# Attention output stage: the fold of the four PV row groups, the softmax denominator and the normalisation, moved from a selector matmul to transposes plus a VectorE sum

A Trainium2 kernel in raw Bass, reviewed for correctness before it was run.

## The reference

~~~python
import numpy as np
import jax
import jax.numpy as jnp
def _softmax(x, axis=-1):
    return jax.nn.softmax(x, axis=axis)
def _gelu(x):
    return jax.nn.gelu(x, approximate=True)
def _silu(x):
    return jax.nn.silu(x)
def _sigmoid(x):
    return jax.nn.sigmoid(x)
def _layernorm(x, axis=-1, eps=1e-05):
    m = jnp.mean(x, axis=axis, keepdims=True)
    v = jnp.var(x, axis=axis, keepdims=True)
    return (x - m) / jnp.sqrt(v + eps)
def _scatter_add(tgt, idx, src, axis=0):
    return tgt.at[idx].add(src)
def _segment_sum(src, seg, n):
    return jax.ops.segment_sum(src, seg, n)
kernel_name = 'mk_adaln_d1_jaxref_r4_58890e'
def setup_inputs(seed: int=0):
    np.random.seed(seed)
    _w = jnp.asarray
    def _L0_attn_setup():
        import jax, jax.numpy as jnp
        import numpy as np
        B, T, EMB, HEADS = (4, 512, 256, 16)
        CHUNK = EMB // HEADS
        key = jax.random.key(seed)
        kx, kq, kk, kv, ku = jax.random.split(key, 5)
        s = CHUNK ** (-0.5)
        return {'x': jax.random.normal(kx, (B, T, EMB), jnp.float32), 'Wq': jax.random.normal(kq, (CHUNK, CHUNK), jnp.float32) * s, 'Wk': jax.random.normal(kk, (CHUNK, CHUNK), jnp.float32) * s, 'Wv': jax.random.normal(kv, (CHUNK, CHUNK), jnp.float32) * s, 'Wu': jax.random.normal(ku, (EMB, EMB), jnp.float32) * EMB ** (-0.5), 'bu': jnp.zeros((EMB,), jnp.float32)}
    _L0_attn_in = _L0_attn_setup()
    def _L0_ffn_setup():
        import jax, jax.numpy as jnp
        import numpy as np
        E = 16
        K = 4
        NG = 4
        TG = 2
        SCALE = 2.5
        NORM_TOPK = True
        H = 256
        I = 128
        SH_I = I * 2
        B, S = (2, 512)
        key = jax.random.key(seed)
        ks = jax.random.split(key, 9)
        def w(k, shape, fan_in):
            return jax.random.normal(k, shape, jnp.float32) * (1.0 / np.sqrt(fan_in))
        return {'hidden_states': jax.random.normal(ks[0], (B, S, H), jnp.float32), 'gate_w': w(ks[1], (E, H), H), 'gate_bias': jnp.zeros((E,), jnp.float32), 'Wg': w(ks[2], (E, I, H), H), 'Wu': w(ks[3], (E, I, H), H), 'Wd': w(ks[4], (E, H, I), I), 'Ws_g': w(ks[5], (SH_I, H), H), 'Ws_u': w(ks[6], (SH_I, H), H), 'Ws_d': w(ks[7], (H, SH_I), SH_I)}
    _L0_ffn_in = _L0_ffn_setup()
    _L0_c = _w((lambda *s: np.random.randn(*s).astype(np.float32) * 0.05)(1, 256))
    _L0_wmod = _w((lambda *s: np.random.randn(*s).astype(np.float32) * 0.05)(256, 6 * 256) * 256 ** (-0.5))
    _d = {'L0_attn_x': _L0_attn_in['x'], 'L0_attn_Wq': _L0_attn_in['Wq'], 'L0_attn_Wk': _L0_attn_in['Wk'], 'L0_attn_Wv': _L0_attn_in['Wv'], 'L0_attn_Wu': _L0_attn_in['Wu'], 'L0_attn_bu': _L0_attn_in['bu'], 'L0_ffn_gate_w': _L0_ffn_in['gate_w'], 'L0_ffn_gate_bias': _L0_ffn_in['gate_bias'], 'L0_ffn_Wg': _L0_ffn_in['Wg'], 'L0_ffn_Wu': _L0_ffn_in['Wu'], 'L0_ffn_Wd': _L0_ffn_in['Wd'], 'L0_ffn_Ws_g': _L0_ffn_in['Ws_g'], 'L0_ffn_Ws_u': _L0_ffn_in['Ws_u'], 'L0_ffn_Ws_d': _L0_ffn_in['Ws_d'], 'L0_c': _L0_c, 'L0_wmod': _L0_wmod}
    _x0 = _d['L0_attn_x']
    _d['L0_attn_x'] = jax.random.normal(jax.random.fold_in(jax.random.key(seed), 1), (1, 4096, 256), dtype=_x0.dtype)
    del _x0
    return _d
def reference(L0_attn_x, L0_attn_Wq, L0_attn_Wk, L0_attn_Wv, L0_attn_Wu, L0_attn_bu, L0_ffn_gate_w, L0_ffn_gate_bias, L0_ffn_Wg, L0_ffn_Wu, L0_ffn_Wd, L0_ffn_Ws_g, L0_ffn_Ws_u, L0_ffn_Ws_d, L0_c, L0_wmod):
    def _L0_attn_ref(x, Wq, Wk, Wv, Wu, bu):
        import jax, jax.numpy as jnp
        import numpy as np
        B, T, EMB, HEADS = (4, 512, 256, 16)
        CHUNK = EMB // HEADS
        b, t, d = x.shape
        h = HEADS
        c = d // h
        xh = x.reshape(b, t, h, c)
        scale = d ** (-0.25)
        q = jnp.einsum('bthc,oc->btho', xh, Wq) * scale
        k = jnp.einsum('bthc,oc->btho', xh, Wk) * scale
        v = jnp.einsum('bthc,oc->btho', xh, Wv)
        scores = jnp.einsum('bihc,bjhc->bhij', q, k)
        i = jnp.arange(t)[:, None]
        j = jnp.arange(t)[None, :]
        scores = jnp.where(j > i, -jnp.inf, scores)
        attn = jax.nn.softmax(scores, axis=-1)
        y = jnp.einsum('bhij,bjhc->bihc', attn, v).reshape(b, t, d)
        return y @ Wu.T + bu
    def _L0_ffn_ref(hidden_states, gate_w, gate_bias, Wg, Wu, Wd, Ws_g, Ws_u, Ws_d):
        import jax, jax.numpy as jnp
        import numpy as np
        E = 16
        K = 4
        NG = 4
        TG = 2
        SCALE = 2.5
        NORM_TOPK = True
        H = 256
        I = 128
        SH_I = I * 2
        B, S = (2, 512)
        x = hidden_states
        b, s, h = x.shape
        n = b * s
        xf = x.reshape(n, h)
        logits = xf @ gate_w.T
        scores = jax.nn.sigmoid(logits)
        sfc = scores + gate_bias
        epg = E // NG
        grp = sfc.reshape(n, NG, epg)
        g_scores = jax.lax.top_k(grp, 2)[0].sum(-1)
        _, gidx = jax.lax.top_k(g_scores, TG)
        gmask = jax.nn.one_hot(gidx, NG, dtype=sfc.dtype).sum(1)
        emask = jnp.repeat(gmask, epg, axis=1)
        masked = jnp.where(emask > 0, sfc, -jnp.inf)
        _, topk_idx = jax.lax.top_k(masked, K)
        topk_w = jnp.take_along_axis(scores, topk_idx, axis=1)
        if K > 1 and NORM_TOPK:
            topk_w = topk_w / (topk_w.sum(-1, keepdims=True) + 1e-20)
        topk_w = topk_w * SCALE
        cw = (jax.nn.one_hot(topk_idx, E, dtype=topk_w.dtype) * topk_w[..., None]).sum(1)
        hg = jnp.einsum('nh,eih->nei', xf, Wg)
        hu = jnp.einsum('nh,eih->nei', xf, Wu)
        act = jax.nn.silu(hg) * hu
        y = jnp.einsum('nei,ne,ehi->nh', act, cw, Wd)
        shared = jax.nn.silu(xf @ Ws_g.T) * (xf @ Ws_u.T) @ Ws_d.T
        y = y + shared
        return (x + y.reshape(b, s, h)).astype(hidden_states.dtype)
    x = L0_attn_x
    mod = (_silu(L0_c) @ L0_wmod).reshape(L0_c.shape[0], 6, 1, -1)
    sa, ca, ga, sb, cb, gb = (mod[:, 0], mod[:, 1], mod[:, 2], mod[:, 3], mod[:, 4], mod[:, 5])
    ga = (2 * (ga >= 0) - 1) * jnp.maximum(jnp.abs(ga), 0.25)
    gb = (2 * (gb >= 0) - 1) * jnp.maximum(jnp.abs(gb), 0.25)
    h = _layernorm(x, axis=-1) * (1 + ca) + sa
    x = x + ga * _L0_attn_ref(h, L0_attn_Wq, L0_attn_Wk, L0_attn_Wv, L0_attn_Wu, L0_attn_bu)
    h = _layernorm(x, axis=-1) * (1 + cb) + sb
    x = x + gb * _L0_ffn_ref(h, L0_ffn_gate_w, L0_ffn_gate_bias, L0_ffn_Wg, L0_ffn_Wu, L0_ffn_Wd, L0_ffn_Ws_g, L0_ffn_Ws_u, L0_ffn_Ws_d)
    return x
_drawn_inputs = setup_inputs
def setup_inputs(seed=0):
    import zlib
    import numpy as np
    out = dict(_drawn_inputs(seed))
    spreads = {'L0_attn_bu': (0.0, 0.1), 'L0_ffn_gate_bias': (0.0, 0.1)}
    factors = {}
    for name, (base, spread) in spreads.items():
        noise = np.random.default_rng([zlib.crc32(name.encode()), seed]).standard_normal(out[name].shape)
        drawn = base * np.exp(spread * noise) if base else spread * noise
        out[name] = jnp.asarray(drawn.astype(out[name].dtype))
    for name, factor in factors.items():
        out[name] = (out[name] * factor).astype(out[name].dtype)
    return out
~~~

## The kernel before

This version passed the check below.

Parts that the change does not touch are left out, as marked.

~~~python
from contextlib import ExitStack
import concourse.bass as bass
from concourse import mybir
F32 = mybir.dt.float32
F32R = mybir.dt.float32r
BF16 = mybir.dt.bfloat16
ALU = mybir.AluOpType
ACT = mybir.ActivationFunctionType
AX_X = mybir.AxisListType.X
P = 128
T = 4096
D = 256
H = 16
C = D // H
NS = D // P
NT = T // P
BW = 512
NB = T // BW
TPB = BW // P
EPS = 1e-5
MASKED = -1e30
FLOOR = 0.25
HPAD = H + 1
QPARTS = (0, 0, 0, 1, 1, 2)
KPARTS = (0, 1, 2, 0, 1, 0)
ROWS = C * len(QPARTS)
SROWS = ROWS + 2
E = 16
TOPK = 4
NG = 4
TG = 2
RSCALE = 2.5
I = 128
U = E + 2
WU = 2 * NS * I + D
LEAD = 5
SW = 1
S_SLOTS = 3
ST_SLOTS = 3
M_SLOTS = 4
def prepare(nc, t, d):
    with ExitStack() as ctx:
        def sb(name, shape, dt):
            return ctx.enter_context(nc.sbuf_tensor(name, shape, dt))
        def sem(name):
            return ctx.enter_context(nc.semaphore(name))
        QKR = 4
# ... lines 48 to 67 left out
        tp = [ctx.enter_context(nc.psum_tensor(f"tp{i}", [P, BW], F32)) for i in range(2)]
        qk = [ctx.enter_context(nc.psum_tensor(f"qk{i}", [P, BW], F32)) for i in range(QKR)]
        modp = ctx.enter_context(nc.psum_tensor("modp", [P, BW], F32))
# ... lines 71 to 79 left out
        GT = NT // 4
        chunks = [(b, s, w) for b in range(NB) for s in range(NS) for w in range(2)]
        with nc.Block() as block:
            @block.sync
            def _(sp):
                xv = d["x"].rearrange("a (n p) c -> p (a n) c", p=P)
                sp.dma_start(ccol[:, :], d["c"].rearrange("a (s p) -> p (a s)", p=P),
                             allow_slow_non_contiguous=True).then_inc(s_c, 16)
                sp.dma_start(wmod[:, :, :], d["wmod"].rearrange("(s p) n -> p s n", p=P)).then_inc(s_wm, 16)
                for g in range(4):
# ... lines 90 to 94 left out
                for c, (b, s, w) in enumerate(chunks):
                    sp.wait_ge(s_p3, c + 1)
                    dst = d["ks" if w else "qs"][:, s * P:(s + 1) * P, b * BW:(b + 1) * BW]
                    sp.dma_start(dst.rearrange("k p n -> p k n"), parts[:, c % QKR, :, :]).then_inc(s_store[c % QKR], 16)
                for i in range(QKR):
# ... lines 100 to 102 left out
            def _(pool):
# ... lines 104 to 109 left out
                pool.memset(half[:, :], -0.5).then_inc(s_const, 1)
                link(pool.memset(t["identf"][:, :], 0.0))
                link(pool.affine_select(out=t["identf"][:, :], in_=t["identf"][:, :], compare_op=ALU.not_equal,
                                        fill=1.0, base=0, pattern=[[-1, P]], channel_multiplier=1))
                link(pool.memset(onb[:, :, :], 1.0))
# ... lines 115 to 126 left out
                for i in range(2):
                    link(pool.memset(t["vpad"][i][:, :, C:32], 0.0))
                    link(pool.memset(t["vpad"][i][:, :, C:C + 1], 1.0))
                    link(pool.memset(t["kst"][i][ROWS:P, :], 1.0))
                    link(pool.memset(t["qst"][i][ROWS:P, :], 0.0))
                pool.memset(half[:, :], -0.5).then_inc(s_const, 1)
                pool.wait_ge(s_const, 2)
                def power(g):
                    pool.wait_ge(s_ve, g + 1)
                    c0, c1 = g * GT, (g + 1) * GT
                    pool.tensor_tensor(rstd[:, c0:c1], ve[:, c0:c1], half[:, c0:c1], ALU.pow).then_inc(s_rstd, 1)
                power(0)
                power(1)
                for c, (b, s, w) in enumerate(chunks):
                    pool.wait_ge(s_p2, c + 1)
                    i = c % QKR
                    pool.tensor_tensor(parts[:, i, 2, :], rest[:, i, :], parts[:, i, 1, :],
                                       ALU.subtract).then_inc(s_p3, 1)
                    if c % 4 == 3 and b % 2 == 0 and b // 2 + 2 < 4:
                        power(b // 2 + 2)
            @block.vector
            def _(dve):
                n = [0]
                def link(ins):
                    n[0] += 1
                    ins.then_inc(s_dve, 1)
                    dve.wait_ge(s_dve, n[0])
                dve.wait_ge(s_const, 2)
                link(dve.tensor_copy(t["identb"][:, :], t["identf"][:, :]))
                link(dve.tensor_tensor(t["sel"][:, :], t["identf"][:, 0:32], t["identf"][:, 32:64], ALU.add))
                link(dve.tensor_tensor(t["sel"][:, :], t["sel"][:, :], t["identf"][:, 64:96], ALU.add))
                link(dve.tensor_tensor(t["sel"][:, :], t["sel"][:, :], t["identf"][:, 96:128], ALU.add))
                dve.wait_ge(s_wr, 16 * 3 * P // C)
                scale = float(D) ** -0.25
                for w in range(3):
                    ins = dve.scalar_tensor_tensor(
                        out=wbd[:, w, :].rearrange("p (h o) -> p h o", o=C), in0=onb[:, :, :],
                        scalar=scale if w < 2 else 1.0, in1=wrep[:, w, :].unsqueeze(1).broadcast_to([P, P // C, C]),
                        op0=ALU.mult, op1=ALU.mult)
                ins.then_inc(s_wbd, 1)
                def modulation():
                    dve.wait_ge(s_modp, 1)
                    link(dve.tensor_copy(t["mod"][:, :], modp[:, 0:12]))
                    for j in (1, 4):
                        dve.tensor_scalar(t["mod"][:, 2 * j:2 * j + 2], t["mod"][:, 2 * j:2 * j + 2],
                                          1.0, None, ALU.add).then_inc(s_mod, 1)
                def gates():
                    floor_gate(t["mod"][:, 10:12], gbt)
                    link(dve.tensor_copy(t["gb"][:, :], gbt[:, 0, :]))
                    link(dve.tensor_copy(gtmp[:, 0, :], modp[0:1, 16:16 + D]))
                    floor_gate(gtmp[:, 0, :], gtmp)
                    link(dve.tensor_copy(grow[:, 0:D], gtmp[:, 0, :]))
                    dve.wait_ge(s_bu, 16)
                    dve.tensor_tensor(grow[:, D:2 * D], gtmp[:, 0, :], burow[:, :], ALU.mult).then_inc(s_mod, 1)
                def floor_gate(src, b):
                    link(dve.tensor_scalar(b[:, 1, :], src, -1.0, None, ALU.mult))
                    link(dve.tensor_tensor(b[:, 1, :], b[:, 1, :], src, ALU.max))
                    link(dve.tensor_scalar(b[:, 2, :], src, 0.0, 2.0, ALU.is_ge, ALU.mult))
                    link(dve.tensor_scalar(b[:, 2, :], b[:, 2, :], -1.0, None, ALU.add))
                    link(dve.tensor_scalar(b[:, 1, :], b[:, 1, :], FLOOR, None, ALU.max))
                    link(dve.tensor_tensor(b[:, 0, :], b[:, 1, :], b[:, 2, :], ALU.mult))
                def statistics(g):
# ... lines 189 to 196 left out
                    dve.tensor_scalar(ve[:, ts[0]:ts[-1] + 1], mv[:, ts[0]:ts[-1] + 1, 1], EPS, None,
                                      ALU.add).then_inc(s_ve, 1)
                def normalised(b):
                    dve.wait_ge(s_rstd, b // 2 + 1)
# ... lines 201 to 257 left out
            def _(pe):
# ... lines 259 to 270 left out
                def turn(b):
                    pe.wait_ge(s_xn, TPB * (b + 1))
                    for s in range(NS):
                        if b:
                            pe.wait_ge(s_hT, NS * (b - 1) + s + 1)
                        for i in range(TPB):
                            ins = pe.transpose(tp[s][:, i * P:(i + 1) * P],
                                               xn[:, b % 2, i, s * P:(s + 1) * P], t["identf"][:, :])
                        ins.then_inc(s_tp, 1)
                turn(0)
                for c, (b, s, w) in enumerate(chunks):
# ... lines 282 to 287 left out
                    pe.matmul(qk[c % QKR][:, :], wbd[:, w, :], hT[:, b, s, :],
                              start=True, stop=True).then_inc(s_qk, 1)
                pe.wait_ge(s_mod, 3)
                pe.matmul(modp[:, :], ones1[:, :], grow[:, :], start=True, stop=True).then_inc(s_bc, 1)
PV_LAG, YO_LAG, MT_LAG = 6, 5, 9
UNITS = [(slot, j, k) for slot in (0, 1) for j in range(NB) for k in range(TPB * (j + 1))]
NU = len(UNITS)
WRAP = 12
# ... lines 296 to 302 left out
def schedule():
# ... lines 304 to 328 left out
    for s in range(NU + WRAP):
# ... lines 330 to 336 left out
        slot, j, k = UNITS[s % NU]
        early = [e for _, e in later if k == 0 and e == ("MT", (slot, j))]
        events += early
        later = [(at, e) for at, e in later if e not in early]
        events.append(("ST", (s, slot, j, k)))
        if k == TPB * NB - 1:
# ... lines 343 to 359 left out
class Ledger:
    def __init__(self, eng, sems):
        self.eng, self.sems = eng, sems
        self.n, self.seen, self.base = {}, {}, {}
    def raised(self, name, by=1):
        self.n[name] = self.n.get(name, 0) + by
        return self.n[name]
    def wait(self, name, mark=None):
        mark = self.n.get(name, 0) if mark is None else mark
        if mark > self.seen.get(name, 0):
            self.seen[name] = mark
            self.eng.wait_ge(self.sems[name], mark - self.base.get(name, 0))
    def settle(self):
        self.eng.drain()
        for name in sorted(self.seen):
            by = self.seen[name] - self.base.get(name, 0)
            if by:
                self.eng.nop().then_inc(self.sems[name], -by)
            self.base[name] = self.seen[name]
    def ahead(self):
        return {name: n - self.base.get(name, 0) for name, n in self.n.items()}
def attend(nc, t, d):
    with ExitStack() as ctx:
        def sb(name, shape, dt):
            return ctx.enter_context(nc.sbuf_tensor(name, shape, dt))
        NP = 8
        prob = sb("prob", [P, NP, BW], F32)
        mx = sb("mx", [P, M_SLOTS, TPB, NB // SW], F32)
        mq = sb("mq", [P, M_SLOTS, TPB], F32)
        nm = sb("nm", [P, M_SLOTS, TPB], F32)
        mt = sb("mt", [P, M_SLOTS, TPB, 2], BF16)
        od = sb("od", [P, 2, BW], F32)
        rl = sb("rl", [P, 2, TPB], F32)
        tok = sb("tok", [1, 2], F32)
        S = [ctx.enter_context(nc.psum_tensor(f"S{i}", [P, SW * BW], F32)) for i in range(S_SLOTS)]
        ST = [ctx.enter_context(nc.psum_tensor(f"ST{i}", [P, BW], F32)) for i in range(ST_SLOTS)]
        O = ctx.enter_context(nc.psum_tensor("O", [P, BW], F32))
        M = ctx.enter_context(nc.psum_tensor("M", [P, BW], F32))
        names = ("s_full", "s_read", "s_last_read", "st_full", "exp_done", "pv_done", "od_done", "m_full",
                 "m_split", "mt_full", "m_copied", "y_full", "y_done", "v_full", "dve_chain", "pool_chain",
                 "heads_free", "stack0", "stack1", "y_chain")
        q = {n: ctx.enter_context(nc.semaphore("at_" + n)) for n in names}
        s_vp, s_vc = ctx.enter_context(nc.semaphore("vp_full")), ctx.enter_context(nc.semaphore("v_copied"))
        qst, kst, vpad = t["qst"], t["kst"], t["vpad"]
        prologue, turn = schedule()
        def run(eng, section, over=()):
            def part(events, h):
                section(events, led, h)
                for name in over:
                    led.wait(name)
                led.settle()
            led = Ledger(eng, q)
            part(prologue, 0)
            before = led.ahead()
            with eng.Fori(0, H // 2) as pair:
                part(turn, pair * 2)
            after = led.ahead()
            assert all(after[k] == before.get(k, 0) for k in after), (before, after)
        LOADED = 16 * (len(QPARTS) + len(KPARTS))
        def load(sp, slot, head):
            row = head * C
            for name, st, parts in (("qs", qst[slot], QPARTS), ("ks", kst[slot], KPARTS)):
# ... lines 422 to 424 left out
        with nc.Block() as block:
# ... lines 426 to 437 left out
            def _(pe):
                read = []
                mrow = {}
                def section(events, led, _):
# ... lines 442 to 444 left out
                    for kind, e in events:
                        if kind == "S":
# ... lines 447 to 450 left out
                            if n >= S_SLOTS:
                                led.wait(*read[n - S_SLOTS])
                            src = "s_last_read" if last else "s_read"
                            read.append((src, led.raised(src)))
                            qc = (TPB * j + r) * P
                            for a in range(k0, k1, BW):
                                b = min(a + BW, k1)
                                diag = b == qc + P
                                ins = pe.matmul(S[n % S_SLOTS][:, a - k0:b - k0], qst[slot][0:ROWS, qc:qc + P],
                                                kst[slot][0:ROWS, a:b], start=True, stop=not diag)
                                if diag:
                                    ins = pe.matmul(S[n % S_SLOTS][:, b - P - k0:b - k0], t["identb"][:, :],
                                                    t["maskq"][:, :], start=False, stop=True)
                            ins.then_inc(q["s_full"], 1)
                        elif kind == "VP":
                            if e >= ST_SLOTS:
                                pe.wait_ge(s_vc, e - ST_SLOTS + 1)
                            for i in range(2):
                                n = 2 * e + i
                                for s in range(NS):
                                    ins = pe.matmul(ST[e % ST_SLOTS][:, i * D + s * P:i * D + (s + 1) * P],
                                                    t["h2"][:, n // TPB, s, n % TPB * P:(n % TPB + 1) * P],
                                                    t["wbd"][:, 2, :], start=True, stop=True)
                            ins.then_inc(s_vp, 1)
                        elif kind == "MT":
# ... lines 476 to 480 left out
                            for i in range(TPB):
                                ins = pe.matmul(M[ROWS:SROWS, i * P:(i + 1) * P], mt[:, j % M_SLOTS, i, :],
                                                t["identb"][:, :], start=True, stop=True)
                            ins.then_inc(q["m_split"], 1)
                            mrow[e] = led.raised("m_copied")
                        elif kind == "ST":
# ... lines 487 to 495 left out
                            ins = pe.matmul(ST[s % ST_SLOTS][:, c0:BW], kst[slot][0:SROWS, k * P:(k + 1) * P],
                                            qst[slot][0:SROWS, q0 + c0:q0 + BW], start=True, stop=not diag)
                            if diag:
                                ins = pe.matmul(ST[s % ST_SLOTS][:, c0:c0 + P], t["identb"][:, :],
                                                t["maskk"][:, :], start=False, stop=True)
                            ins.then_inc(q["st_full"], 1)
                            led.raised("exp_done")
                        elif kind == "PV":
                            g, slot, j, G = e
                            if G == 0:
                                led.wait("od_done")
                                if j == 0:
                                    led.raised("v_full")
                                    led.wait("v_full")
                            led.wait("exp_done", TPB * (g + 1))
                            for r in range(TPB):
                                k = TPB * G + r
                                c0 = r * P if G == j else 0
                                row = 32 * r if j else 0
                                ins = pe.matmul(O[row:row + 32, c0:BW], vpad[slot][:, k, :],
                                                prob[:, (TPB * g + r) % NP, c0:BW],
                                                start=(G == 0 if j else r == 0),
                                                stop=(G == j if j else r == 3), tile_position=(0, row),
                                                skip_group_check=True)
                            ins.then_inc(q["pv_done"], 1)
                            if G == j:
                                led.raised("od_done")
                        elif kind == "YO":
                            slot, j = e
                            led.wait("od_done")
                            led.wait("m_copied")
                            led.wait("y_done")
                            rows = P if j else 32
                            for i in range(TPB):
                                ins = pe.matmul(M[:, 32 * i:32 * i + 32], od[0:rows, j % 2, i * P:(i + 1) * P],
                                                t["sel"][0:rows, :], start=True, stop=True)
                            ins.then_inc(q["y_full"], 1)
                            led.raised("y_done")
                run(pe, section, over=("m_copied", "y_done"))
            @block.scalar
            def _(act):
                def vcopy(slot, head):
                    act.activation(vpad[slot][:, :, 0:C], t["v"][:, :, bass.ds(head * C, C)],
                                   ACT.Copy).then_inc(q["v_full"], 1)
                def section(events, led, h):
                    for kind, e in events:
                        if kind == "VP":
                            act.wait_ge(s_vp, e + 1)
                            act.activation(t["v"][:, 2 * e:2 * e + 2, 0:D],
                                           ST[e % ST_SLOTS][:, :].rearrange("p (a n) -> p a n", a=2),
                                           ACT.Copy).then_inc(s_vc, 1)
                        elif kind == "MT":
                            slot, j = e
                            led.raised("m_split")
                            led.wait("m_split")
                            act.activation(qst[slot][ROWS:SROWS, j * BW:(j + 1) * BW], M[ROWS:SROWS, :],
                                           ACT.Copy).then_inc(q["m_copied"], 1)
                        elif kind == "ST":
                            s, slot, j, k = e
                            led.raised("st_full")
                            led.wait("st_full")
                            if s % TPB == 0:
                                led.wait("pv_done", (s - NP) // TPB + 1)
                            c0 = max(0, k - TPB * j) * P
                            act.activation(prob[:, s % NP, c0:BW], ST[s % ST_SLOTS][:, c0:BW],
# ... lines 561 to 563 left out
                        elif kind == "OD":
                            slot, j = e
                            led.wait("pv_done")
                            rows = P if j else 32
                            act.activation(od[0:rows, j % 2, :], O[0:rows, :], ACT.Copy).then_inc(q["od_done"], 1)
                        elif kind == "V":
                            if events is prologue:
                                act.wait_ge(s_vc, NT // 2)
                                vcopy(0, 0)
                            else:
                                vcopy(e, h + (1 if e else 2))
                        elif kind == "FREE":
                            act.activation(tok[:, 0:1], t["mod"][0:1, 0:1], ACT.Copy).then_inc(q["heads_free"], 1)
                run(act, section)
            @block.vector
            def _(dve):
                def section(events, led, h):
                    for kind, e in events:
                        if kind == "S":
                            n, (slot, j, r, c, k0, k1), last = e
                            led.raised("s_full")
                            led.wait("s_full")
                            ins = dve.tensor_reduce(mx[:, j % M_SLOTS, r, c:c + 1], S[n % S_SLOTS][:, 0:k1 - k0],
                                                    AX_X, ALU.max)
                            if not last:
                                ins.then_inc(q["s_read"], 1)
                                continue
                            ins.then_inc(q["dve_chain"], 1)
                            led.raised("dve_chain")
                            led.wait("dve_chain")
                            dve.tensor_reduce(mq[:, j % M_SLOTS, :], mx[:, j % M_SLOTS, :, 0:c + 1], AX_X,
                                              ALU.max).then_inc(q["m_full"], 1)
                        elif kind == "YO":
                            slot, j = e
                            led.raised("y_full")
                            led.wait("y_full")
                            y = M[:, 0:32 * TPB].rearrange("p (a c) -> p a c", c=32)
                            dve.reciprocal(rl[:, j % 2, :], y[:, :, C]).then_inc(q["y_chain"], 1)
                            led.raised("y_chain")
                            led.wait("y_chain")
                            dve.tensor_tensor(
                                t["y"][:, TPB * j:TPB * j + TPB, bass.ds((h + slot) * C, C)], y[:, :, 0:C],
                                rl[:, j % 2, :].unsqueeze(2).broadcast_to([P, TPB, C]),
                                ALU.mult).then_inc(q["y_done"], 1)
                run(dve, section)
            @block.gpsimd
            def _(pool):
                def section(events, led, h):
                    for kind, e in events:
                        if kind == "X":
                            x = t["x"][:, bass.ds(h * 2 + e, 1), :].rearrange("p a n -> p (a n)")
                            pool.tensor_tensor(x, x, t["gab"][:, D:2 * D], ALU.add)
                        elif kind == "S" and e[2]:
                            j = e[1][1] % M_SLOTS
                            led.raised("m_full")
                            led.wait("m_full")
                            pool.tensor_scalar(nm[:, j, :], mq[:, j, :], -1.0, None,
                                               ALU.mult).then_inc(q["s_last_read"], 1)
                            pool.tensor_scalar(mt[:, j, :, 0], mq[:, j, :], -1.0, None,
                                               ALU.mult).then_inc(q["pool_chain"], 1)
                            led.raised("pool_chain")
                            led.wait("pool_chain")
                            pool.tensor_tensor(mt[:, j, :, 1], nm[:, j, :], mt[:, j, :, 0],
                                               ALU.subtract).then_inc(q["mt_full"], 1)
                run(pool, section)
def project(nc, t, d):
    with ExitStack() as ctx:
        def sb(name, shape, dt):
            return ctx.enter_context(nc.sbuf_tensor(name, shape, dt))
        def sem(name):
            return ctx.enter_context(nc.semaphore(name))
        WR = 3
        QT = 2 * TPB
# ... lines 637 to 658 left out
        tpy = [ctx.enter_context(nc.psum_tensor(f"tpy{i}", [P, BW], F32)) for i in range(2)]
        pj = [ctx.enter_context(nc.psum_tensor(f"pj{i}", [P, BW], F32)) for i in range(2)]
        tpx = [ctx.enter_context(nc.psum_tensor(f"tpx{i}", [P, BW], F32)) for i in range(2)]
        gl = [ctx.enter_context(nc.psum_tensor(f"gl{i}", [P, 2, P], F32)) for i in range(2)]
# ... lines 663 to 669 left out
        STEPS = NB + 5
        with nc.Block() as block:
# ... lines 672 to 737 left out
            def _(dve):
# ... lines 739 to 746 left out
                def residual(b):
                    for i in range(2):
                        dve.wait_ge(s_pj, 2 * b + i + 1)
                        x = t["x"][:, TPB * b + 2 * i:TPB * b + 2 * i + 2, :]
                        dve.tensor_tensor(x, x, pj[i][:, :].rearrange("p (a n) -> p a n", a=2),
                                          ALU.add).then_inc(s_x1r, 1)
                    dve.wait_ge(s_x1r, 2 * b + 2)
                    for i in range(TPB):
# ... lines 755 to 758 left out
                    link(ins)
                    dve.tensor_scalar(ve[:, b % 2, :], mv[:, b % 2, :, 1], EPS, None, ALU.add).then_inc(s_ve, 1)
                def normalised(b):
                    dve.wait_ge(s_rstd, b + 1)
# ... lines 763 to 767 left out
                def router(g):
# ... lines 769 to 771 left out
                    link(dve.tensor_tensor(sfc[:, :, :], score, bias[:, :].unsqueeze(1).broadcast_to([P, QT, E]),
                                           ALU.add))
                    g4 = sfc[:, :, :].rearrange("p t (g k) -> p t g k", k=E // NG)
                    pairs = [(a, b) for a in range(4) for b in range(a + 1, 4)]
                    for m, (a, b) in enumerate(pairs):
                        dst = gtmp if m else gs
                        link(dve.tensor_tensor(dst[:, :, :], g4[:, :, :, a], g4[:, :, :, b], ALU.add))
                        if m:
                            link(dve.tensor_tensor(gs[:, :, :], gs[:, :, :], gtmp[:, :, :], ALU.max))
# ... lines 781 to 783 left out
                    for k in range(1, NG):
                        n = NG - k
                        link(dve.tensor_tensor(gtmp[:, :, 0:n], gs[:, :, 0:n], gs[:, :, k:NG], ALU.is_ge))
                        link(dve.tensor_tensor(grank[:, :, k:NG], grank[:, :, k:NG], gtmp[:, :, 0:n], ALU.add))
                        link(dve.tensor_tensor(grank[:, :, 0:n], grank[:, :, 0:n], gtmp[:, :, 0:n], ALU.subtract))
                    link(dve.tensor_scalar(gtmp[:, :, :], grank[:, :, :], float(TG) - 0.5, None, ALU.is_lt))
                    keep = gtmp[:, :, :].unsqueeze(3).broadcast_to([P, QT, NG, E // NG])
                    link(dve.tensor_tensor(g4, g4, keep, ALU.mult))
                    link(dve.tensor_scalar(gtmp[:, :, :], gtmp[:, :, :], -1.0, -MASKED, ALU.add, ALU.mult))
                    link(dve.tensor_tensor(g4, g4, keep, ALU.add))
                    for i in range(QT):
                        ins = dve.max(top[:, i, :], sfc[:, i, :])
# ... lines 796 to 801 left out
                    link(dve.tensor_tensor(score, score, left[:, :, :], ALU.mult))
                    link(dve.tensor_reduce(wsum[:, :], score, AX_X, ALU.add))
                    link(dve.tensor_scalar(wsum[:, :], wsum[:, :], 1e-20, None, ALU.add))
                    link(dve.reciprocal(wsum[:, :], wsum[:, :]))
                    link(dve.tensor_scalar(wsum[:, :], wsum[:, :], RSCALE, None, ALU.mult))
                    dve.tensor_tensor(cwe[:, g, :].rearrange("p (e a) -> p a e", e=E), score,
# ... lines 808 to 816 left out
            def _(pe):
                def turn(b):
                    for s in range(NS):
                        if b >= 1:
                            pe.wait_ge(s_yT, NS * (b - 1) + s + 1)
                        for i in range(TPB):
                            ins = pe.transpose(tpy[s][:, i * P:(i + 1) * P],
                                               t["y"][:, TPB * b + i, s * P:(s + 1) * P], t["identf"][:, :])
                        ins.then_inc(s_tpy, 1)
                def proj(b):
# ... lines 827 to 836 left out
                def normed(b):
                    pe.wait_ge(s_xn, TPB * (b + 1))
                    for s in range(NS):
                        if b >= 1:
                            pe.wait_ge(s_h2, NS * (b - 1) + s + 1)
                        for i in range(TPB):
                            ins = pe.transpose(tpx[s][:, i * P:(i + 1) * P], xn[:, b % 2, i, s * P:(s + 1) * P],
                                               t["identf"][:, :])
                        ins.then_inc(s_tpx, 1)
                def logits(b):
# ... lines 847 to 857 left out
                def weights(g):
                    pe.wait_ge(s_cw, g + 1)
                    pe.transpose(gl[g % 2][:, 1, :], cwe[:, g, :], t["identf"][:, :]).then_inc(s_tpc, 1)
                for k in range(STEPS):
                    if k < NB:
# ... lines 863 to 874 left out
def experts(nc, t, d):
    with ExitStack() as ctx:
        def sb(name, shape, dt):
            return ctx.enter_context(nc.sbuf_tensor(name, shape, dt))
        whi, wlo, h2 = t["whi"], t["wlo"], t["h2"]
        HC = E // 4
# ... lines 881 to 889 left out
        hg = [ctx.enter_context(nc.psum_tensor(f"hg{i}", [P, BW], F32)) for i in range(2)]
        hu = [ctx.enter_context(nc.psum_tensor(f"hu{i}", [P, BW], F32)) for i in range(2)]
        ya = [ctx.enter_context(nc.psum_tensor(f"ya{i}", [P, NS, BW], F32)) for i in range(2)]
# ... lines 893 to 895 left out
        q = {n: ctx.enter_context(nc.semaphore("ex_" + n)) for n in names}
# ... lines 897 to 904 left out
        NQ = len(seq)
        with nc.Block() as block:
# ... lines 907 to 943 left out
            def _(pe):
# ... lines 945 to 967 left out
                def back(p):
                    pe.wait_ge(q["z_full"], 2 * p + 2)
                    out = ya[p][:, :, :].rearrange("p s (i n) -> p (s i) n", n=D)
                    for i in range(TPB):
                        for s in range(NS):
                            ins = pe.transpose(out[:, i, s * P:(s + 1) * P], z[:, s, i * P:(i + 1) * P],
                                               t["identf"][:, :])
                    ins.then_inc(q["zt_full"], 1)
                with pe.Fori(0, NB // 2):
# ... lines 977 to 1011 left out
            def _(dve):
                with dve.Fori(0, NB // 2) as pair:
                    b = pair * 2
                    chain = [0]
                    def summed(p):
                        dve.wait_ge(q["y_full"], p + 1)
                        for s in range(NS):
                            dve.tensor_tensor(z[:, s, :], ya[p][:, s, :],
                                              h2[:, bass.ds(b + p, 1), s, :].rearrange("p a n -> p (a n)"), ALU.add).then_inc(q["z_add"], 1)
                    def result(p):
                        dve.wait_ge(q["zt_full"], p + 1)
                        dve.wait_ge(q[f"x1_in{p}"], 16)
                        dve.tensor_tensor(x1[:, p, :], x1[:, p, :], ya[p][:, :, :].rearrange("p s n -> p (s n)"),
                                          ALU.add).then_inc(q["out_full"], 1)
                    for n in range(NQ):
                        p, u = seq[n]
                        dve.wait_ge(q["silu"], n + 1)
                        if u < E:
# ... lines 1030 to 1035 left out
                            dve.tensor_tensor(pr[:, n % 2, :], sg[:, n % 2, :], cwb[:, u % (2 * HC), :],
                                              ALU.mult).then_inc(q["pr_full"], 1)
                        else:
                            dve.tensor_tensor(pr[:, n % 2, :], sg[:, n % 2, :], hu[n % 2][:, :],
                                              ALU.mult).then_inc(q["pr_full"], 1)
                        dve.wait_ge(q["ahi_done"], n + 1)
                        dve.tensor_tensor(alo[:, n % 2, :], pr[:, n % 2, :], ahi[:, n % 2, :],
                                          ALU.subtract).then_inc(q["act_full"], 1)
                        if n == U:
                            summed(0)
                        if n == U + 4:
                            result(0)
                    summed(1)
                    result(1)
                    settle(dve, (("silu", NQ), ("dve_chain", chain[0]), ("ahi_done", NQ), ("y_full", 2),
                                 ("zt_full", 2), ("cw_in0", 64), ("cw_in1", 64), ("x1_in0", 16), ("x1_in1", 16)))
def build(nc, d):
    with ExitStack() as ctx:
        def sb(c, name, shape, dt):
            return c.enter_context(nc.sbuf_tensor(name, shape, dt))
        t = {}
        t["identf"] = sb(ctx, "identf", [P, P], F32)
        t["mod"] = sb(ctx, "mod", [P, 12], F32)
        t["gb"] = sb(ctx, "gb", [P, NS], F32)
        t["h2"] = sb(ctx, "h2", [P, NB, NS, BW], F32)
        t["y"] = t["h2"][:, :, :, :].rearrange("p b s n -> p (b s n)").rearrange("p (i n) -> p i n", n=D)
        with ExitStack() as mid:
            t["gab"] = sb(mid, "gab", [P, 2 * D], F32)
            t["x"] = sb(mid, "xres", [P, NT, D], F32)
            with ExitStack() as early:
                t["identb"] = sb(early, "identb", [P, P], BF16)
                t["maskq"] = sb(early, "maskq", [P, P], BF16)
                t["maskk"] = sb(early, "maskk", [P, P], BF16)
                t["sel"] = sb(early, "sel", [P, 32], F32)
                t["wbd"] = sb(early, "wbd", [P, 3, P], F32)
                t["v"] = sb(early, "v", [P, NT, HPAD * C], F32)
                t["vpad"] = [sb(early, f"vpad{i}", [P, NT, 32], F32) for i in range(2)]
                t["qst"] = [sb(early, f"qst{i}", [P, T], BF16) for i in range(2)]
                t["kst"] = [sb(early, f"kst{i}", [P, T], BF16) for i in range(2)]
                prepare(nc, t, d)
                attend(nc, t, d)
            for name in ("whi", "wlo"):
                t[name] = ctx.enter_context(nc.sbuf_tensor(name, [P, U, WU], F32R, side="right"))
            project(nc, t, d)
        experts(nc, t, d)
_OUT = ((1, T, D), "float32")
def kernel(**inputs):
    import numpy as _np
    import concourse.bacc as _bacc
    from concourse.bass_utils import run_bass_kernel_spmd as _run
    a = {k: _np.asarray(v) for k, v in inputs.items()}
    def units(w, s):
        both = _np.concatenate([w, s.reshape(2, I, D)], axis=0)
        return both.transpose(0, 2, 1).reshape(U, NS, P, I).transpose(0, 2, 1, 3).reshape(U, P, NS * I)
    down = _np.concatenate([a["L0_ffn_Wd"].transpose(0, 2, 1), a["L0_ffn_Ws_d"].T.reshape(2, I, D)], axis=0)
    arrays = {
        "x": a["L0_attn_x"], "c": a["L0_c"], "wmod": a["L0_wmod"], "bu": a["L0_attn_bu"],
        "WqT": a["L0_attn_Wq"].T, "WkT": a["L0_attn_Wk"].T, "WvT": a["L0_attn_Wv"].T,
        "WuT": a["L0_attn_Wu"].T, "gwT": a["L0_ffn_gate_w"].T, "gbias": a["L0_ffn_gate_bias"],
        "wcat": _np.concatenate([units(a["L0_ffn_Wg"], a["L0_ffn_Ws_g"]),
                                 units(a["L0_ffn_Wu"], a["L0_ffn_Ws_u"]), down], axis=2),
    }
    arrays = {f"in_{k}": _np.ascontiguousarray(v) for k, v in arrays.items()}
    nc = _bacc.Bacc("TRN2", target_bir_lowering=False, num_devices=1)
    d = {k[3:]: nc.dram_tensor(k, v.shape, mybir.dt.from_np(v.dtype), kind="ExternalInput").ap()
         for k, v in arrays.items()}
    for name in ("qs", "ks"):
        d[name] = nc.dram_tensor(name, [3, HPAD * C, T], BF16).ap()
    d["x1"] = nc.dram_tensor("x1", [NB, P, TPB * D], F32).ap()
    d["cw"] = nc.dram_tensor("cw", [NB // 2, E, 2 * BW], F32).ap()
    out = nc.dram_tensor("out_0", _OUT[0], mybir.dt.from_np(_np.dtype(_OUT[1])), kind="ExternalOutput").ap()
# ... lines 1107 to 1111 left out
~~~

## The change

The attention output sits in PSUM as four 32-row partial groups, which the earlier version added by multiplying with a stacked-identity matrix `sel` on TensorE. The new version only transposes `od` on TensorE and lets VectorE add the four groups with one strided `tensor_reduce` from PSUM into a new SBUF tile `ys`; for `j == 0`, where there is a single group, a plain copy is used. The reciprocal and the scaling then read `ys` rather than PSUM. The `sel` tile and the three adds that built it are removed.

~~~diff
--- before.py
+++ after.py
@@ -152,11 +152,8 @@
                     ins.then_inc(s_dve, 1)
                     dve.wait_ge(s_dve, n[0])
                 dve.wait_ge(s_const, 2)
                 link(dve.tensor_copy(t["identb"][:, :], t["identf"][:, :]))
-                link(dve.tensor_tensor(t["sel"][:, :], t["identf"][:, 0:32], t["identf"][:, 32:64], ALU.add))
-                link(dve.tensor_tensor(t["sel"][:, :], t["sel"][:, :], t["identf"][:, 64:96], ALU.add))
-                link(dve.tensor_tensor(t["sel"][:, :], t["sel"][:, :], t["identf"][:, 96:128], ALU.add))
                 dve.wait_ge(s_wr, 16 * 3 * P // C)
                 scale = float(D) ** -0.25
                 for w in range(3):
                     ins = dve.scalar_tensor_tensor(
@@ -388,8 +385,9 @@
         mq = sb("mq", [P, M_SLOTS, TPB], F32)
         nm = sb("nm", [P, M_SLOTS, TPB], F32)
         mt = sb("mt", [P, M_SLOTS, TPB, 2], BF16)
         od = sb("od", [P, 2, BW], F32)
+        ys = sb("ys", [P, 2, TPB, C + 1], F32)
         rl = sb("rl", [P, 2, TPB], F32)
         tok = sb("tok", [1, 2], F32)
         S = [ctx.enter_context(nc.psum_tensor(f"S{i}", [P, SW * BW], F32)) for i in range(S_SLOTS)]
         ST = [ctx.enter_context(nc.psum_tensor(f"ST{i}", [P, BW], F32)) for i in range(ST_SLOTS)]
@@ -526,10 +524,10 @@
                             led.wait("m_copied")
                             led.wait("y_done")
                             rows = P if j else 32
                             for i in range(TPB):
-                                ins = pe.matmul(M[:, 32 * i:32 * i + 32], od[0:rows, j % 2, i * P:(i + 1) * P],
-                                                t["sel"][0:rows, :], start=True, stop=True)
+                                ins = pe.transpose(M[:, i * P:i * P + rows], od[0:rows, j % 2, i * P:(i + 1) * P],
+                                                   t["identf"][0:rows, 0:rows])
                             ins.then_inc(q["y_full"], 1)
                             led.raised("y_done")
                 run(pe, section, over=("m_copied", "y_done"))
             @block.scalar
@@ -596,12 +594,18 @@
                         elif kind == "YO":
                             slot, j = e
                             led.raised("y_full")
                             led.wait("y_full")
-                            y = M[:, 0:32 * TPB].rearrange("p (a c) -> p a c", c=32)
-                            dve.reciprocal(rl[:, j % 2, :], y[:, :, C]).then_inc(q["y_chain"], 1)
+                            y = ys[:, j % 2, :, :]
+                            if j:
+                                part = M[:, :].rearrange("p (a r c) -> p a c r", a=TPB, r=4)[:, :, 0:C + 1, :]
+                                dve.tensor_reduce(y, part, AX_X, ALU.add).then_inc(q["y_chain"], 1)
+                            else:
+                                part = M[:, :].rearrange("p (a c) -> p a c", a=TPB)[:, :, 0:C + 1]
+                                dve.tensor_copy(y, part).then_inc(q["y_chain"], 1)
                             led.raised("y_chain")
                             led.wait("y_chain")
+                            dve.reciprocal(rl[:, j % 2, :], y[:, :, C]).then_inc(q["y_chain"], 1)
                             dve.tensor_tensor(
                                 t["y"][:, TPB * j:TPB * j + TPB, bass.ds((h + slot) * C, C)], y[:, :, 0:C],
                                 rl[:, j % 2, :].unsqueeze(2).broadcast_to([P, TPB, C]),
                                 ALU.mult).then_inc(q["y_done"], 1)
@@ -1065,9 +1069,8 @@
             with ExitStack() as early:
                 t["identb"] = sb(early, "identb", [P, P], BF16)
                 t["maskq"] = sb(early, "maskq", [P, P], BF16)
                 t["maskk"] = sb(early, "maskk", [P, P], BF16)
-                t["sel"] = sb(early, "sel", [P, 32], F32)
                 t["wbd"] = sb(early, "wbd", [P, 3, P], F32)
                 t["v"] = sb(early, "v", [P, NT, HPAD * C], F32)
                 t["vpad"] = [sb(early, f"vpad{i}", [P, NT, 32], F32) for i in range(2)]
                 t["qst"] = [sb(early, f"qst{i}", [P, T], BF16) for i in range(2)]
~~~

## The check

The check is the build for the chip, then a run in the instruction-level simulator with its race detector on. The run must end, and the outputs must be finite and agree with the reference within bounds. The ways it can end:

A. it passes
B. a data race: two accesses to the same memory (SBUF, PSUM or DRAM) that nothing orders, a PSUM bank conflict among them
C. a semaphore race: a wait that different increments can meet, or an increment or clear that is not ordered with a wait and can change what the wait sees
D. deadlock or hang: instructions wait on each other for ever, whether the build finds the cycle, the simulator stops, or the run times out
E. NaN or inf turns up in an output or on the way
F. wrong values: finite, but they differ from the reference by more than the check allows
G. a read of memory that was never written or still holds another tile's data, or an access out of bounds
H. the build refuses the kernel: no space, an operand or instruction that the hardware rules do not allow, or a check of the builder such as low-precision accumulation
I. the chip stops the program with an error

## The review, before the run

**Chain inside one YO on VectorE (least trusted).** There are now three dependent instructions where there were two.
- The first is the reduce or copy from `M` into `ys`, which raises `y_chain` by 1. It is followed by `led.raised("y_chain")` and `led.wait("y_chain")`.
- The second is `dve.reciprocal(rl[:, j % 2, :], y[:, :, C]).then_inc(q["y_chain"], 1)`.
- The third is the `tensor_tensor`, which reads `rl[:, j % 2, :]`.

The only wait stands before the reciprocal, and nothing stands between the reciprocal and its reader. In the old code that same wait sat after the reciprocal and protected `rl`.

VectorE running in program order does not close this. The Trainium skill, "VectorE: DVE Perf Modes", says a same-engine read-after-write is not made safe by the pipeline drain, and that a small statistic used by the next instruction was read stale. The rest of the kernel agrees: `link` waits after each dependent step, and the pool's `mt` step waits on `pool_chain`. So `rl` is written and read with nothing ordering the two, from the first YO on.

**Count of `y_chain`.** Each YO raises the semaphore twice, but the ledger records one.
- First YO: the wait is for 1. The copy gives 1, then the reciprocal gives 2.
- Second YO: the wait is for 2, which the first YO's reciprocal has already met. The second YO's reduce, which brings 3, is not awaited, so the reciprocal also races on `ys`.
- `settle` subtracts only the ledger's count. With 16 YOs per loop turn, 32 real increments lose 16, and the surplus grows.

The ledger's closing `assert` sees only its own numbers and does not notice. This slack makes later waits meaningless, but it takes effect only from the second YO, after the `rl` hazard. A surplus lets waits pass early, so it cannot hang.

**PSUM bank `M`.** The transposes write `M[:, i * P:i * P + rows]`, at most 4 × 128 = 512 fp32 columns, which is exactly one bank. PE still waits on `od_done`, `m_copied` and `y_done` before writing. `y_done` is raised by the last VectorE instruction, after the reduce that reads `M`. The MT matmuls already spanned all 512 columns on rows 96–97, so they needed ordering against YO before the change. Safe.

**Transpose shapes.** The input is `[rows, 128]`, the identity `[rows, rows]` and the output `[128, rows]`, all F32, with operands starting at partition 0. `identf` is allocated in the outer scope and written in `prepare`. Safe.

**Layout of the sum.** Column `a*128 + 32*r + c` holds group `r`, channel `c`, of query subtile `a`. The view `"p (a r c) -> p a c r"` with `a=4, r=4` gives `c=32`. Slicing to 17 and reducing the innermost axis matches `ys` at `[P, 4, 17]`. For `j == 0` only 32 columns per subtile are written and 17 are read, so nothing unwritten is touched. Column 16 is the ones column of `vpad`, the denominator.

**VectorE operand rules.** The reduce and the copy each take one PSUM input. The later instructions read SBUF only, all starting at partition 0.

**Reuse of `ys` and `rl`.** Both have two slots by `j % 2`. PE's wait on `y_done` before each YO separates the uses across YOs.

**Space.** `ys` adds 544 bytes per partition. The attention-stage tiles come to roughly 165–170 KiB against about 208 KiB usable.

**Removal of `sel`.** The three deleted `link` calls counted themselves, so the remaining local counts stay consistent. The only visible reader was the old YO matmul.

**Numerics.** An fp32 transpose followed by an fp32 sum of four values is at least as accurate as before. On a chip a stale `rl` could give NaN or wrong values; in the check the race detector should stop the run.

Chances: A 4%, B 83%, C 6%, D 1%, E 1%, F 2%, G 1%, H 2%, I 0%.

Forecast: B

## The result

The version failed with a data race.

~~~text
RaceCondition: Single-core race (core 0)
READ(rl) without proper synchronization with prior op WRITE(rl) which is DVE instruction #236, but this READ is only synchronized with DVE instructions through #235.
Prior Instruction I-4110 : DVE Reciprocal wait:S[at_y_chain]>=1 out=[dt.float32@rl_set:[[8, 128], [1, 4]]] in=[dt.float32@ys_set+16:[[136, 128], [17, 4]]]  update:S[at_y_chain]++1
Current Instruction I-4111 : DVE TensorTensor out=[dt.float32@h2_set:R[DVE_tmp_4118][[8192, 128], [256, 4], [1, 16]]] in=[dt.float32@ys_set:[[136, 128], [17, 4], [1, 16]], dt.float32@rl_set:[[8, 128], [1, 4], [0, 16]]] op=AluOpType.mult  update:S[at_y_done]++1
~~~

## The repair

A later version passed the same check. Against the failing version:

~~~diff
--- before.py
+++ after.py
@@ -599,18 +599,20 @@
                             if j:
                                 part = M[:, :].rearrange("p (a r c) -> p a c r", a=TPB, r=4)[:, :, 0:C + 1, :]
                                 dve.tensor_reduce(y, part, AX_X, ALU.add).then_inc(q["y_chain"], 1)
                             else:
                                 part = M[:, :].rearrange("p (a c) -> p a c", a=TPB)[:, :, 0:C + 1]
                                 dve.tensor_copy(y, part).then_inc(q["y_chain"], 1)
                             led.raised("y_chain")
                             led.wait("y_chain")
                             dve.reciprocal(rl[:, j % 2, :], y[:, :, C]).then_inc(q["y_chain"], 1)
+                            led.raised("y_chain")
+                            led.wait("y_chain")
                             dve.tensor_tensor(
                                 t["y"][:, TPB * j:TPB * j + TPB, bass.ds((h + slot) * C, C)], y[:, :, 0:C],
                                 rl[:, j % 2, :].unsqueeze(2).broadcast_to([P, TPB, C]),
                                 ALU.mult).then_inc(q["y_done"], 1)
                 run(dve, section)
             @block.gpsimd
             def _(pool):
                 def section(events, led, h):
                     for kind, e in events:
~~~

## Why

**Cause.** After the change, the VectorE part of each YO has three dependent steps but only one wait between them.

- The `tensor_reduce` (or `tensor_copy` for `j == 0`) writes `ys` and raises `y_chain`.
- `led.raised("y_chain")` and `led.wait("y_chain")` order the next step after that write.
- `dve.reciprocal(rl[:, j % 2, :], y[:, :, C]).then_inc(q["y_chain"], 1)` reads `ys` and writes `rl`.
- The `dve.tensor_tensor(` that scales `y` reads `rl[:, j % 2, :]`.

Nothing waits between the last two. Before the change, the reciprocal stood above the `raised`/`wait` pair, so the pair protected `rl`. In the diff that pair is unchanged context. The reciprocal is deleted above it and added below it, so the pair now protects `ys` only.

**The message.** The prior instruction is the Reciprocal with `wait:S[at_y_chain]>=1`, an output in `rl_set` and `update:S[at_y_chain]++1`. The current instruction is the TensorTensor. It reads `ys_set` and `rl_set`, updates `at_y_done`, and is printed with no wait.

The Reciprocal is DVE instruction #236, and the read is ordered only "through #235". This fits the code: the one wait covers the write of `ys` placed just before the reciprocal and stops there. The extra increment that the reciprocal sends to `y_chain` is waited on by nobody in that YO. A wait for 1 is what the ledger emits for the first YO it counts from a settled base.

**The second defect behind it.** Two increments per YO were recorded as one. The first YO really brings the semaphore to 2. The second YO's wait, for 2, is then already met before its own reduce finishes, so the reciprocal's read of `ys` loses its order as well. A turn has 2 × `NB` = 16 YOs, so 32 increments against 16 that `settle` takes back. The run stopped on `rl` before any message about this.

**The repair.** Two lines are added after the reciprocal: `led.raised("y_chain")` and `led.wait("y_chain")`. The first YO now waits for 1 before the reciprocal and for 2 before the `tensor_tensor`. The second waits for 3 and 4. Over a turn, 32 increments are recorded, waited for and subtracted. The TensorTensor is therefore held until the reciprocal has completed, which is a cure and does not merely silence the check.

Both lines are needed.

- With `led.wait` alone, `mark` would equal the value already in `seen`, so the test `mark > self.seen.get(name, 0)` would fail and no wait would be emitted (not run).
- With `led.raised` alone, `rl` would still be read unordered. The last increment of a turn would also be recorded but not waited for, so `settle` would take back 31 of 32, and the closing `assert` would fail if the prologue holds no YO (not run).

**Not involved.** The repair leaves the transposes into `M`, the strided view, the `ys` tile, the `j == 0` copy and the removal of `sel` as they were. The repaired version passed with all of them.

**Not settled.** The evidence does not show whether the simulator's values would have differed without the detector. It also does not show what would have been reported for `ys` or for the growing surplus on `y_chain` had the `rl` race been fixed alone.

## On a chip

Probably yes: the multiply could read an old or never-written `rl` and scale attention outputs by a wrong denominator. This rests on the Trainium skill, "VectorE: DVE Perf Modes", which reports stale same-engine reads between consecutive VectorE instructions with no semaphore, measured on trn2. The page did not measure this exact pair, a reciprocal followed by a broadcast tensor operand, and no chip run is shown.

## The review in hindsight

The forecast and the place were right. The deciding step was to list the three dependent VectorE instructions and notice that "The only wait stands before the reciprocal, and nothing stands between the reciprocal and its reader", then compare with the old order, in which the same wait stood after the reciprocal. The message names that pair of instructions and that buffer.

The count of increments against ledger entries was also useful. It placed the surplus as taking effect from the second YO, after the `rl` hazard. The repair's added `led.raised` corrects that count too.

One support is looser than it reads. The stale statistic on the cited page was a `[P,1]` per-partition scalar operand, whereas here `rl` is a broadcast tensor input. The page backs the general rule that program order is not enough, rather than this exact pair.

## What to carry to other kernels

When a step is added to a chain of dependent instructions on one engine, list every producer and its reader again and find the wait between each pair. A wait left in place as unchanged context may now protect a different buffer. Match each `then_inc` with one entry in whatever counts the semaphore, because an unrecorded increment lets the next trip's wait pass early. On VectorE, program order alone does not make a read after a write safe.
